# A change to a kernel

A Trainium2 kernel in Tile for eight cores. Each change is traced through the code before it is run; then its result is given, and at the end why.

## The inputs

From the reference program:

~~~python
kernel_name = 'mk_xattn_ffn_d1_seqx_r8_9e84fe'
~~~

The reference program's inputs, by name, type and shape, before any split over the cores:

~~~text
x: bfloat16 [4, 256, 256]
ctx_1024: bfloat16 [4, 256, 128]
L0_xattn_Wq: bfloat16 [256, 2048]
L0_xattn_Wk: bfloat16 [128, 2048]
L0_xattn_Wv: bfloat16 [128, 2048]
L0_xattn_Wo: bfloat16 [2048, 256]
L0_xattn_gq: bfloat16 [128]
L0_xattn_gk: bfloat16 [128]
L0_ffn_W_fc: bfloat16 [1024, 256]
L0_ffn_W_proj: bfloat16 [256, 1024]
~~~

## The kernel

This version passes the check below.

~~~python
import numpy as np
import concourse.bass as bass
import concourse.tile as tile
from concourse import mybir
from concourse.libnrt import (
    PhysicalAddress,
    get_dma_mask_from_physical,
    logical_to_physical_core_id,
)
F32 = mybir.dt.float32
BF16 = mybir.dt.bfloat16
ACT = mybir.ActivationFunctionType
OP = mybir.AluOpType
AX = mybir.AxisListType
ET = mybir.EngineType
ALL = ("core_a", "core_b", "hbm")
BATCH = ("core_a", "core_b")
REPS = float(np.sqrt(np.finfo(np.float32).eps))
MAGIC = 1.5 * 2.0 ** 23
BANK = {'pS00': 1,
 'pS01': 4,
 'pS02': 0,
 'pS03': 7,
 'pS10': 5,
 'pS11': 1,
 'pS12': 6,
 'pS13': 2,
 'pa00': 4,
 'pa01': 3,
 'pa02': 7,
 'pa10': 1,
 'pa11': 3,
 'pa12': 5,
 'pbk0': 5,
 'pbk1': 2,
 'pbk2': 6,
 'pbk3': 7,
 'pbq00': 1,
 'pbq01': 0,
 'pbq10': 5,
 'pbq11': 2,
 'pg': 6,
 'ph0': 1,
 'ph1': 2,
 'ph2': 3,
 'ph3': 4,
 'pk0': 5,
 'pk1': 0,
 'pk2': 1,
 'pk3': 3,
 'pks0': 5,
 'pks1': 1,
 'pn': 6,
 'po0': 4,
 'pq00': 2,
 'pq01': 6,
 'pq10': 0,
 'pq11': 4,
 'pqs00': 2,
 'pqs01': 6,
 'pqs10': 5,
 'pqs11': 1,
 'ps_c': 6,
 'pst': 7,
 'psw': 0,
 'psx0': 2,
 'psx1': 4,
 'psx2': 0,
 'pt00': 4,
 'pt01': 6,
 'pt02': 7,
 'pt10': 1,
 'pt11': 3,
 'pt12': 5,
 'pv00': 4,
 'pv01': 3,
 'pv10': 0,
 'pv11': 7,
 'pw': 7,
 'pxT': 7,
 'py': 5,
 'ra0': 0,
 'ra1': 1,
 'sn': 0}
GROUP = [list(range(8))]
P = 128
def input_shard_spec():
    return {
        "x": (BATCH, None, None),
        "ctx_1024": (BATCH, None, None),
        "L0_xattn_Wq": (None, "hbm"),
        "L0_xattn_Wk": (None, "hbm"),
        "L0_xattn_Wv": (None, "hbm"),
        "L0_xattn_Wo": ("hbm", None),
        "L0_ffn_W_fc": (ALL, None),
        "L0_ffn_W_proj": (None, ALL),
    }
def _peer(arm, rank):
    lg = arm.logical - arm.logical % 8 + rank
    phys = logical_to_physical_core_id(lg, arm.node_id_4, trn_type="TRN2")
    pa = PhysicalAddress.from_phys(phys)
    return pa, get_dma_mask_from_physical(arm.pa.phys, phys)
def _inc_to_rank0(rank):
    return 0 if rank == 0 else 16 if rank < 4 else 8
def kernel(tc, ins, outs):
    nc = tc.nc
    x, ctx = ins["x"], ins["ctx_1024"]
    Wq, Wk, Wv, Wo = (ins["L0_xattn_" + k] for k in ("Wq", "Wk", "Wv", "Wo"))
    gq, gk = ins["L0_xattn_gq"], ins["L0_xattn_gk"]
    Wfc, Wproj = ins["L0_ffn_W_fc"], ins["L0_ffn_W_proj"]
    out = outs[0]
    V, S, T, G = nc.vector, nc.scalar, nc.tensor, nc.gpsimd
    from contextlib import ExitStack
    with ExitStack() as es:
        sb = es.enter_context(tc.sbuf_pool(name="sb", bufs=1))
        pp = es.enter_context(tc.psum_pool(name="pp", bufs=1))
        def bank(name, shape, dt=F32):
            return pp.tile(shape, dt, name=name, tag="b%d" % BANK[name])
        def st(name, shape, dt=BF16):
            return sb.tile(shape, dt, name=name)
        x_sb = st("x_sb", [P, 2, 256])
        c_sb = st("c_sb", [P, 2, 128])
        wq_sb = st("wq_sb", [P, 2, 1024])
        wk_sb = st("wk_sb", [P, 1024])
        wv_sb = st("wv_sb", [P, 1024])
        wo_sb = st("wo_sb", [P, 8, 256])
        wf_sb = st("wf_sb", [P, 512])
        g_sb = st("g_sb", [P, 2])
        wg = st("wg", [P, 8, 512])
        wmine = st("wmine", [P, 512])
        recv = st("recv", [P, 256])
        part = st("part", [P, 256])
        gat = st("gat", [P, 8, 256])
        es.enter_context(tc.manual_schedule(
            engines={ET.PE, ET.Activation, ET.DVE, ET.Pool, ET.SP}))
        nc.sync.dma_start(out=c_sb[:], in_=ctx[0].rearrange("(c p) d -> p c d", p=P))
        S.dma_start(out=x_sb[:], in_=x[0].rearrange("(t p) d -> p t d", p=P))
        nc.sync.dma_start(out=wk_sb[:, 0:512], in_=Wk[:, 0:512])
        S.dma_start(out=wk_sb[:, 512:1024], in_=Wk[:, 512:1024])
        wqv = Wq.rearrange("(c p) n -> p c n", p=P)
        nc.sync.dma_start(out=wq_sb[:, :, 0:512], in_=wqv[:, :, 0:512])
        nc.sync.dma_start(out=wq_sb[:, :, 512:1024], in_=wqv[:, :, 512:1024])
        nc.sync.dma_start(out=wf_sb[:, 0:256], in_=Wfc[:, :])
        nc.sync.dma_start(out=wf_sb[:, 256:512].rearrange("p (t h) -> p t h", t=2),
                          in_=Wproj.rearrange("(t p) h -> p t h", p=P))
        S.preload_act_table_set("natural_log_exp_and_others")
        ident = st("ident", [P, P])
        ones = st("ones", [P, P])
        epsk = st("epsk", [P, 1], F32)
        epsr = st("epsr", [P, 1], F32)
        G.memset(ones[:], 1.0)
        G.affine_select(out=ident[:], in_=ones[:], pattern=[[-1, P]], compare_op=OP.is_equal,
                        fill=0.0, base=0, channel_multiplier=1)
        G.dma_start(out=g_sb[:, 0:1], in_=gq.rearrange("(p o) -> p o", o=1))
        G.dma_start(out=g_sb[:, 1:2], in_=gk.rearrange("(p o) -> p o", o=1))
        nc.sync.dma_start(out=wv_sb[:], in_=Wv[:, :])
        nc.sync.dma_start(out=wo_sb[:], in_=Wo.rearrange("(h p) n -> p h n", p=P))
        v_sb = st("v_sb", [P, 2, 8, 129])
        G.memset(v_sb[:, :, :, 128:129], 1.0)
        warm = st("warm", [P, 512])
        V.memset(warm[:], 0.0)
        V.memset(epsk[:], 1e-5)
        V.memset(epsr[:], REPS * 1e-5)
        V.memset(gat[:], 0.0)
        id256 = st("id256", [P, P])
        V.tensor_scalar(id256[:], ident[:], 1.0 / 256, None, OP.mult)
        half = nc.vector.partition_id() % 2
        cT = st("cT", [P, 256])
        pw = bank("pw", [P, 512])
        def spin(n):
            for _ in range(n):
                T.matmul(pw[:], warm[:, 0:P], warm[:], start=True, stop=True)
        spin(4)
        ps = bank("ps_c", [P, 256], BF16)
        for c in range(2):
            T.transpose(ps[:, c * P:(c + 1) * P], c_sb[:, c, :], ident[:])
        V.tensor_copy(cT[:], ps[:])
        spin(1)
        xsum = st("xsum", [P, 2], F32)
        xj = st("xj", [P, 2, 256])
        xn = st("xn", [P, 2, 256])
        for t in range(2):
            S.activation(xj[:, t, :], x_sb[:, t, :], ACT.Copy, accum_out=xsum[:, t:t + 1])
        for t in range(2):
            slot = 1 - half if t == 0 else half
            V.tensor_scalar(xn[:, bass.ds(slot, 1), :], x_sb[:, t:t + 1, :], 256.0, xsum[:, t:t + 1],
                            OP.mult, OP.subtract)
        xT = st("xT", [P, 2, 2, P])
        xss = st("xss", [P, 2], F32)
        kraw = st("kraw", [P, 8, 256])
        sqk = st("sqk", [P, 8, 256])
        kT = st("kT", [P, 8, 256])
        kg = st("kg", [P, 8, 256])
        qraw = st("qraw", [P, 2, 8, P])
        sqq = st("sqq", [P, 2, 8, P])
        qT = st("qT", [P, 2, 8, P])
        gg = st("gg", [P, 1], F32)
        rk = st("rk", [P, 2, 2, 4], F32)
        rkb = st("rkb", [P, 2, 2, 4])
        rq = st("rq", [P, 2, 8], F32)
        rqb = st("rqb", [P, 2, 8])
        pT = st("pT", [P, 2, 8, 2, P])
        on = st("on", [P, 2, 8, P])
        oT = st("oT", [P, 2, 8, P])
        rc = st("rc", [P, 2, 8], F32)
        QG = True
        HG = [[(0, 3), (3, 6), (6, 8)], [(0, 3), (3, 6), (6, 8)]]
        tl = {}
        def x_tr(t):
            psx = tl["psx", t] = bank("psx%d" % t, [P, 2, P], BF16)
            for c in range(2):
                T.transpose(psx[:, c, :], xn[:, t, c * P:(c + 1) * P], ident[:])
        def x_ev(t):
            V.tensor_copy(xT[:, t], tl["psx", t][:])
        def x_ss(t):
            V.tensor_tensor_reduce(xj[:, t, :], xn[:, t, :], xn[:, t, :], 0.5e-5,
                                   65536.0 * 128 * 1e-10, OP.mult, OP.add, xss[:, t:t + 1])
        def k_mm(j):
            pk = tl["pk", j] = bank("pk%d" % j, [P, 2, 256])
            for i in range(2):
                h = 2 * j + i
                T.matmul(pk[:, i, :], wk_sb[:, h * P:(h + 1) * P], cT[:], start=True, stop=True)
        def copy(dst, src, eng):
            if eng is S:
                S.copy(dst, src)
            else:
                V.tensor_copy(dst, src)
        def k_raw(j, eng):
            copy(kraw[:, 2 * j:2 * j + 2, :], tl["pk", j][:], eng)
        def k_sq(j, eng):
            hs = slice(2 * j, 2 * j + 2)
            eng.tensor_tensor(sqk[:, hs, :], kraw[:, hs, :], kraw[:, hs, :], OP.mult)
        def k_g(j, eng):
            hs = slice(2 * j, 2 * j + 2)
            if eng is V:
                V.tensor_scalar(kg[:, hs, :], kraw[:, hs, :], gg[:], None, OP.mult)
            else:
                G.tensor_tensor(kg[:, hs, :], kraw[:, hs, :],
                                gg[:].unsqueeze(2).broadcast_to([P, 2, 256]), OP.mult)
        def k_ss(j):
            a = j // 2
            if j % 2 == 0:
                tl["pks", a] = bank("pks%d" % a, [P, 2, 4])
            for h in (2 * j, 2 * j + 1):
                for c in range(2):
                    T.matmul(tl["pks", a][:, c, h % 4:h % 4 + 1], sqk[:, h, c * P:(c + 1) * P],
                             ones[:, 0:1], start=True, stop=True)
        def k_ln(a):
            S.activation(rk[:, a], tl["pks", a][:], ACT.Ln, bias=epsk[:], scale=1.0 / 128)
        def k_ex(a):
            S.activation(rkb[:, a], rk[:, a], ACT.Exp, scale=-0.5)
        def k_bt(j):
            pb = tl["pbk", j] = bank("pbk%d" % j, [P, 2, 256], BF16)
            for i in range(2):
                h = 2 * j + i
                for c in range(2):
                    T.transpose(pb[:, i, c * P:(c + 1) * P],
                                rkb[:, j // 2, c, h % 4:h % 4 + 1].broadcast_to([P, P]), ident[:])
        def k_scale(j):
            hs = slice(2 * j, 2 * j + 2)
            V.tensor_tensor(kT[:, hs, :], tl["pbk", j][:], kg[:, hs, :], OP.mult)
        def q_mm(t, g):
            pq = tl["pq", t, g] = bank("pq%d%d" % (t, g), [P, 4, P])
            for j in range(4):
                h = 4 * g + j
                for c in range(2):
                    T.matmul(pq[:, j, :], wq_sb[:, c, h * P:(h + 1) * P], xT[:, t, c, :],
                             start=c == 0, stop=c == 1)
        def q_raw(t, g, eng):
            copy(qraw[:, t, 4 * g:4 * g + 4, :], tl["pq", t, g][:], eng)
        def q_sq(t, g, eng):
            gs = slice(4 * g, 4 * g + 4)
            eng.tensor_tensor(sqq[:, t, gs, :], qraw[:, t, gs, :], qraw[:, t, gs, :], OP.mult)
        def q_ss(t, g):
            if ("pqs", t) not in tl or QG:
                tl["pqs", t] = tl["pqs", t, g] = bank("pqs%d%d" % (t, g), [P, 8])
            for h in range(4 * g, 4 * g + 4):
                T.matmul(tl["pqs", t][:, h:h + 1], sqq[:, t, h, :], ones[:, 0:1],
                         start=True, stop=True)
        def q_ln(t, g=None):
            hs = slice(0, 8) if g is None else slice(4 * g, 4 * g + 4)
            S.activation(rq[:, t, hs], tl["pqs", t, g or 0][:, hs], ACT.Ln, bias=xss[:, t:t + 1])
        def q_ex(t, g=None):
            hs = slice(0, 8) if g is None else slice(4 * g, 4 * g + 4)
            S.activation(rqb[:, t, hs], rq[:, t, hs], ACT.Exp, scale=-0.5)
        def q_bt(t, g):
            pb = tl["pbq", t, g] = bank("pbq%d%d" % (t, g), [P, 4, P], BF16)
            for j in range(4):
                T.transpose(pb[:, j, :], rqb[:, t, 4 * g + j:4 * g + j + 1].broadcast_to([P, P]),
                            ident[:])
        def q_scale(t, g):
            gs = slice(4 * g, 4 * g + 4)
            V.tensor_tensor(qT[:, t, gs, :], tl["pbq", t, g][:], qraw[:, t, gs, :], OP.mult)
        def v_mm(c, s):
            pv = tl["pv", c, s] = bank("pv%d%d" % (c, s), [P, 4, P])
            T.matmul(pv[:], cT[:, c * P:(c + 1) * P], wv_sb[:, s * 512:(s + 1) * 512],
                     start=True, stop=True)
        def v_ev(c, s, eng):
            copy(v_sb[:, c, 4 * s:4 * s + 4, 0:128], tl["pv", c, s][:], eng)
        def s_mm(t, j):
            pS = tl["pS", t, j] = bank("pS%d%d" % (t, j), [P, 2, 2, P])
            for i in range(2):
                h = 2 * j + i
                for c in range(2):
                    T.matmul(pS[:, i, c, :], kT[:, h, c * P:(c + 1) * P], qT[:, t, h, :],
                             start=True, stop=True)
        def s_exp(t, j):
            S.activation(pT[:, t, 2 * j:2 * j + 2], tl["pS", t, j][:], ACT.Exp)
        pe = st("pe", [P, 256])
        nmx = st("nmx", [P, 1], F32)
        def flag():
            G.tensor_tensor(gab[:], g_sb[:, 0:1], g_sb[:, 1:2], OP.mult)
            G.tensor_tensor(gab[:], gab[:], gab[:], OP.mult)
            G.tensor_reduce(gmx[:], gab[:], AX.C, OP.max)
            G.tensor_scalar(gflag[:], gmx[:], 25.0, None, OP.is_gt)
        def true_max(t):
            for h in range(8):
                sn = bank("sn", [P, 256])
                T.matmul(sn[:], qT[:, t, h, :], kT[:, h, :], start=True, stop=True)
                V.tensor_reduce(nmx[:], sn[:], AX.X, OP.max)
                V.tensor_scalar(nmx[:], nmx[:], -1.0, None, OP.mult)
                S.activation(pe[:], sn[:], ACT.Exp, bias=nmx[:])
                pn = bank("pn", [P, 2, P], BF16)
                for c in range(2):
                    T.transpose(pn[:, c, :], pe[:, c * P:(c + 1) * P], ident[:])
                V.tensor_copy(pT[:, t, h], pn[:])
        def av(t, k, tile=None):
            a, b = HG[t][k]
            pa = tl["pa", t, k] = tile or bank("pa%d%d" % (t, k), [P, b - a, 129])
            for h in range(a, b):
                for c in range(2):
                    T.matmul(pa[:, h - a, :], pT[:, t, h, c, :], v_sb[:, c, h, :],
                             start=c == 0, stop=c == 1)
        def o_rc(t, k):
            a, b = HG[t][k]
            V.reciprocal(rc[:, t, a:b], tl["pa", t, k][:, :, 128])
        def o_norm(t, k, eng):
            a, b = HG[t][k]
            pa = tl["pa", t, k]
            if eng is V:
                V.tensor_tensor(on[:, t, a:b, :], pa[:, :, 0:128],
                                rc[:, t, a:b].unsqueeze(2).broadcast_to([P, b - a, P]), OP.mult)
            else:
                for h in range(a, b):
                    S.activation(on[:, t, h, :], pa[:, h - a, 0:128], ACT.Copy,
                                 scale=rc[:, t, h:h + 1])
        def o_tr(t, k, tile=None):
            a, b = HG[t][k]
            pt = tl["pt", t, k] = tile or bank("pt%d%d" % (t, k), [P, b - a, P], BF16)
            for h in range(a, b):
                T.transpose(pt[:, h - a, :], on[:, t, h, :], ident[:])
        def o_ev(t, k, eng):
            a, b = HG[t][k]
            copy(oT[:, t, a:b, :], tl["pt", t, k][:], eng)
        def wo(k, tile=None):
            if k == 0:
                tl["po"] = tile or bank("po0", [P, 256])
            a, b = HG[0][k]
            for h in range(a, b):
                T.matmul(tl["po"][:], oT[:, 0, h, :], wo_sb[:, h, :], start=h == 0, stop=h == 7)
        def wot(k):
            a, b = HG[1][k]
            for h in range(a, b):
                for c in range(2):
                    T.matmul(tl["pxT"][:, c, :], wo_sb[:, h, c * P:(c + 1) * P], oT[:, 1, h, :],
                             start=False, stop=False)
        def wot_x():
            tl["pxT"] = bank("pxT", [P, 2, P])
            T.matmul(tl["pxT"][:], id256[:], xT[:, 1], start=True, stop=False)
        w3 = wf_sb[:].rearrange("p (g e) -> p g e", e=64)
        sc = st("sc", [P, 8], F32)
        scb = st("scb", [P, 8])
        rsc = st("rsc", [P, 8], F32)
        wr = st("wr", [P, 8, 64])
        wm = st("wm", [P, 1], F32)
        wt = st("wt", [P, 8, 64])
        wtf = wt[:].rearrange("p g e -> p (g e)")
        bc8 = [P, 8, 64]
        def w_scale():
            V.tensor_reduce(sc[:], w3, AX.X, OP.add, apply_absolute_value=True)
            V.tensor_scalar(scb[:], sc[:], 1.0 / 64, 1e-8, OP.mult, OP.max)
            V.reciprocal(rsc[:], scb[:])
        def w_ratio():
            G.tensor_tensor(wr[:], w3, rsc[:].unsqueeze(2).broadcast_to(bc8), OP.mult)
        def w_round():
            V.tensor_scalar(wr[:], wr[:], MAGIC, MAGIC, OP.add, OP.subtract)
            V.tensor_scalar(wr[:], wr[:], 1.0, -1.0, OP.min, OP.max)
        def w_mul():
            G.tensor_tensor(wt[:, 4:8], wr[:, 4:8],
                            scb[:, 4:8].unsqueeze(2).broadcast_to([P, 4, 64]), OP.mult)
        def w_cen():
            V.tensor_tensor_reduce(wt[:, 0:4], wr[:, 0:4],
                                   scb[:, 0:4].unsqueeze(2).broadcast_to([P, 4, 64]),
                                   1.0 / 256, 0.0, OP.mult, OP.add, wm[:])
            V.tensor_scalar(wt[:, 0:4], wt[:, 0:4], 256.0, wm[:], OP.mult, OP.subtract)
        def w_copy(eng):
            copy(wmine[:], tl["psw"][:], eng)
        def w_send():
            return cc.remote_dma_broadcast_einops(
                wg[:], wmine[:], remote_sem=cc.sems[0], repeat="R p f -> S p R f")
        def part_copy(eng):
            copy(part[:], tl["po"][:], eng)
        def part_send():
            for arm in tc.SwitchCoreId([ET.Pool], n=256):
                pa_, mask = _peer(arm, (arm.logical % 8) ^ 1)
                cc.remote_dma(recv[:], part[:], remote_sem=cc.sems[1], pid=pa_.pnc,
                              routing_id=pa_.rid, dma_engine_mask=mask)
            cc.wait_inc(cc.sems[1], 16, acquire=[recv[:]])
        def w_tr():
            psw = tl["psw"] = bank("psw", [P, 512], BF16)
            for i in range(4):
                T.transpose(psw[:, i * P:(i + 1) * P], wtf[:, i * P:(i + 1) * P], ident[:])
        gab = st("gab", [P, 1], F32)
        gmx = st("gmx", [1, 1], F32)
        gflag = st("gflag", [1, 1], mybir.dt.int32)
        cc = es.enter_context(tc.collective(
            replica_groups=GROUP, shared_outs=[wg[:], recv[:], gat[:]], sems=4))
        k_mm(1)
        k_mm(2)
        k_raw(1, S)
        x_tr(0)
        x_ss(1)
        k_raw(2, S)
        k_mm(3)
        flag()
        x_ev(0)
        x_tr(1)
        x_ss(0)
        k_raw(3, S)
        k_mm(0)
        k_sq(1, V)
        q_mm(0, 0)
        k_raw(0, S)
        V.tensor_tensor(gg[:], g_sb[:, 0:1], g_sb[:, 1:2], OP.mult)
        k_sq(2, G)
        x_ev(1)
        unsafe = nc.values_load(gflag[:], engines=[ET.PE, ET.Activation, ET.DVE],
                                min_val=0, max_val=1)
        q_mm(0, 1)
        k_sq(3, V)
        q_raw(0, 0, S)
        k_g(0, V)
        q_mm(1, 1)
        k_sq(0, V)
        q_raw(0, 1, S)
        q_mm(1, 0)
        k_g(2, G)
        q_sq(0, 0, V)
        q_raw(1, 1, S)
        k_ss(2)
        q_sq(0, 1, V)
        k_ss(3)
        v_mm(0, 1)
        v_mm(1, 1)
        k_ln(1)
        q_raw(1, 0, S)
        q_sq(1, 1, V)
        k_ss(0)
        k_g(1, G)
        k_ss(1)
        q_ss(0, 0)
        q_ss(0, 1)
        v_mm(0, 0)
        w_scale()
        k_ln(0)
        q_ss(1, 1)
        q_ln(0, 0)
        v_mm(1, 0)
        k_ex(0)
        k_ex(1)
        q_ln(0, 1)
        k_bt(1)
        k_g(3, G)
        q_ex(0, 0)
        q_ln(1, 1)
        k_bt(0)
        q_sq(1, 0, V)
        v_ev(1, 1, S)
        k_bt(2)
        k_scale(1)
        q_bt(0, 0)
        q_ex(1, 1)
        q_ex(0, 1)
        k_scale(0)
        v_ev(1, 0, S)
        w_ratio()
        k_bt(3)
        q_scale(0, 0)
        q_bt(1, 1)
        v_ev(0, 0, S)
        q_ss(1, 0)
        k_scale(3)
        q_bt(0, 1)
        s_mm(0, 0)
        q_scale(1, 1)
        q_ln(1, 0)
        s_mm(0, 1)
        q_ex(1, 0)
        k_scale(2)
        s_exp(0, 0)
        s_mm(1, 3)
        q_scale(0, 1)
        q_bt(1, 0)
        s_exp(0, 1)
        s_mm(1, 2)
        w_round()
        s_mm(0, 2)
        s_exp(1, 3)
        s_mm(0, 3)
        q_scale(1, 0)
        w_mul()
        av(0, 0)
        s_exp(0, 2)
        w_cen()
        s_mm(1, 0)
        v_ev(0, 1, S)
        s_mm(1, 1)
        o_rc(0, 0)
        w_tr()
        o_norm(0, 0, V)
        s_exp(0, 3)
        av(0, 1)
        w_copy(V)
        inc = w_send()
        s_exp(1, 0)
        o_tr(0, 0)
        av(0, 2)
        o_rc(0, 1)
        s_exp(1, 1)
        o_norm(0, 1, V)
        s_exp(1, 2)
        with tc.If(unsafe != 0):
            true_max(0)
            true_max(1)
            av(0, 0, bank("ra0", [P, HG[0][0][1] - HG[0][0][0], 129]))
            o_rc(0, 0)
            o_norm(0, 0, V)
            av(0, 1, bank("ra1", [P, HG[0][1][1] - HG[0][1][0], 129]))
            o_tr(0, 0, tl["pt", 0, 0])
            av(0, 2, tl["pa", 0, 2])
            o_rc(0, 1)
            o_norm(0, 1, V)
        av(1, 2)
        o_rc(0, 2)
        o_norm(0, 2, V)
        av(1, 0)
        o_ev(0, 0, S)
        o_tr(0, 1)
        o_tr(0, 2)
        o_rc(1, 0)
        o_rc(1, 2)
        av(1, 1)
        o_ev(0, 1, V)
        o_norm(1, 2, S)
        o_ev(0, 2, V)
        wo(0)
        o_rc(1, 1)
        o_norm(1, 0, S)
        wo(1)
        o_norm(1, 1, V)
        wo(2)
        o_tr(1, 2)
        o_tr(1, 0)
        part_copy(S)
        part_send()
        wot_x()
        o_ev(1, 2, V)
        o_tr(1, 1)
        o_ev(1, 0, V)
        wot(2)
        o_ev(1, 1, V)
        wot(0)
        wot(1)
        x2 = st("x2", [P, 256], F32)
        xT2 = st("xT2", [P, 2, P])
        xm = st("xm", [P, 1], F32)
        st2 = st("st2", [P, 1], F32)
        sx2 = st("sx2", [P, 2, P])
        mv2 = st("mv2", [P, 2], F32)
        be = st("be", [P, 1], F32)
        pxT = tl["pxT"]
        for c in range(2):
            T.matmul(pxT[:, c, :], recv[:, c * P:(c + 1) * P], ident[:], start=False, stop=c == 1)
        for c in range(2):
            S.copy(xT2[:, c], pxT[:, c])
        V.tensor_scalar(xm[:], xsum[:, bass.ds(half, 1)], 1.0 / 256, None, OP.mult)
        cc.wait_inc(cc.sems[0], inc, acquire=[wg[:]])
        rl = st("rl", [P, 8, P])
        h2 = st("h2", [P, 8, P])
        ph = [None] * 4
        def f1():
            for k in range(4):
                ph[k] = bank("ph%d" % k, [P, 2, P])
            steps = [(r, c) for r in range(8) for c in range(2)]
            steps.remove((2, 0))
            for r, c in [steps[0], (2, 0)] + steps[1:]:
                T.matmul(ph[r // 2][:, r % 2, :], wg[:, r, c * P:(c + 1) * P], xT2[:, c, :],
                         start=c == 0, stop=c == 1)
        def f2(a, b):
            for r in range(a, b):
                T.matmul(py[:], h2[:, r, :], wg[:, r, 256:512], start=r == 0, stop=r == 7)
        def qsum(a, b):
            for r in range(a, b):
                T.matmul(pst[:, 2:3], q4[:, r, :], ones[:, 0:1], start=r == 0, stop=r == 7)
        pst = bank("pst", [P, 3])
        q4 = st("q4", [P, 8, P])
        S.activation(sx2[:], xT2[:], ACT.Square, scale=16.0)
        f1()
        for c in range(2):
            T.matmul(pst[:, 0:1], xT2[:, c, :], ones[:, 0:1], start=c == 0, stop=c == 1)
        for c in range(2):
            T.matmul(pst[:, 1:2], sx2[:, c, :], ones[:, 0:1], start=c == 0, stop=c == 1)
        psx2 = bank("psx2", [P, 2, P], BF16)
        for c in range(2):
            T.transpose(psx2[:, c, :], xT2[:, c, :], ident[:])
        py = bank("py", [P, 256])
        for k in range(4):
            S.activation(rl[:, 2 * k:2 * k + 2, :], ph[k][:], ACT.Relu)
        rk_ = [rl[:, 2 * k:2 * k + 2, :] for k in range(4)]
        hk = [h2[:, 2 * k:2 * k + 2, :] for k in range(4)]
        qk = [q4[:, 2 * k:2 * k + 2, :] for k in range(4)]
        V.tensor_tensor(hk[0], rk_[0], rk_[0], OP.mult)
        G.tensor_tensor(qk[0], hk[0], hk[0], OP.mult)
        V.tensor_tensor(hk[1], rk_[1], rk_[1], OP.mult)
        V.tensor_copy(mv2[:], pst[:, 0:2])
        V.tensor_tensor(hk[2], rk_[2], rk_[2], OP.mult)
        V.tensor_tensor(hk[3], rk_[3], rk_[3], OP.mult)
        V.scalar_tensor_tensor(st2[:], mv2[:, 0:1], mv2[:, 0:1], mv2[:, 1:2], OP.mult, OP.subtract)
        S.activation(qk[1], hk[1], ACT.Square)
        S.activation(qk[2], hk[2], ACT.Square)
        V.tensor_tensor(qk[3], hk[3], hk[3], OP.mult)
        S.activation(be[:], st2[:], ACT.Square, bias=epsr[:], scale=-REPS / 65536)
        V.tensor_scalar(x2[:], psx2[:].rearrange("p c q -> p (c q)"), xm[:], None, OP.add)
        f2(0, 6)
        qsum(0, 4)
        f2(6, 7)
        qsum(4, 8)
        f2(7, 8)
        rf = st("rf", [P, 1], F32)
        S.activation(rf[:], pst[:, 2:3], ACT.Ln, bias=be[:], scale=1.0 / 1024)
        S.activation(rf[:], rf[:], ACT.Exp, scale=-0.5)
        V.scalar_tensor_tensor(gat[:, 0, :], py[:], rf[:], x2[:], OP.mult, OP.add)
        for arm in tc.SwitchCoreId([ET.Pool], n=256):
            rank = arm.logical % 8
            if rank == 0:
                cc.wait_inc(cc.sems[2], sum(map(_inc_to_rank0, range(4))), acquire=[gat[:, 1:4, :]])
                cc.wait_inc(cc.sems[3], sum(map(_inc_to_rank0, range(4, 8))),
                            acquire=[gat[:, 4:8, :]])
            else:
                pa_, mask = _peer(arm, 0)
                assert bin(mask).count("1") == _inc_to_rank0(rank)
                cc.remote_dma(gat[:, rank, :], gat[:, 0, :], remote_sem=cc.sems[2 + rank // 4], pid=pa_.pnc,
                              routing_id=pa_.rid, dma_engine_mask=mask)
        ov = out[:, :, :].flatten().rearrange("(r p d) -> p r d", p=P, d=256)
        nc.sync.dma_start(out=ov[:, 0:1, :], in_=gat[:, 0:1, :])
        nc.sync.dma_start(out=ov[:, 1:4, :], in_=gat[:, 1:4, :])
        S.dma_start(out=ov[:, 4:8, :], in_=gat[:, 4:8, :])
~~~

## The check

Each version is built for the chip and then run in the instruction-level simulator with its race detector on. The run must end, and the outputs must be finite and agree with the reference within bounds. A version can fail by a data race, a semaphore race, a deadlock, NaN or inf, wrong values, a read of memory that it has not written, or a refusal by the build. The simulator fills memory that was never written with NaN and refuses most reads of bytes that still belong to an earlier tile. Tile gives a tile its slot at its first write; tiles of one tag take their slots in the order in which the code first writes them, while other ready work may be reordered; a deadlock over slots is found when the kernel is built.

## Change 1, to the kernel above

~~~diff
--- before.py
+++ after.py
@@ -17,70 +17,64 @@
 BATCH = ("core_a", "core_b")
 REPS = float(np.sqrt(np.finfo(np.float32).eps))
 MAGIC = 1.5 * 2.0 ** 23
-BANK = {'pS00': 1,
- 'pS01': 4,
- 'pS02': 0,
- 'pS03': 7,
- 'pS10': 5,
- 'pS11': 1,
- 'pS12': 6,
- 'pS13': 2,
- 'pa00': 4,
- 'pa01': 3,
- 'pa02': 7,
- 'pa10': 1,
- 'pa11': 3,
- 'pa12': 5,
- 'pbk0': 5,
- 'pbk1': 2,
- 'pbk2': 6,
- 'pbk3': 7,
+BANK = {'pS0': 1,
+ 'pS1': 3,
+ 'pS2': 0,
+ 'pS3': 6,
+ 'pS4': 6,
+ 'pS5': 7,
+ 'pS6': 0,
+ 'pS7': 1,
+ 'pa00': 3,
+ 'pa01': 5,
+ 'pa02': 0,
+ 'pa10': 2,
+ 'pa11': 6,
+ 'pa12': 1,
  'pbq00': 1,
- 'pbq01': 0,
- 'pbq10': 5,
- 'pbq11': 2,
- 'pg': 6,
- 'ph0': 1,
- 'ph1': 2,
- 'ph2': 3,
- 'ph3': 4,
- 'pk0': 5,
+ 'pbq01': 7,
+ 'pbq10': 6,
+ 'pbq11': 4,
+ 'pg': 7,
+ 'ph0': 2,
+ 'ph1': 3,
+ 'ph2': 4,
+ 'ph3': 5,
+ 'pk0': 0,
  'pk1': 0,
- 'pk2': 1,
- 'pk3': 3,
- 'pks0': 5,
- 'pks1': 1,
- 'pn': 6,
- 'po0': 4,
+ 'pk2': 5,
+ 'pk3': 1,
+ 'pks0': 1,
+ 'pks1': 6,
+ 'pn': 7,
+ 'po0': 3,
  'pq00': 2,
- 'pq01': 6,
+ 'pq01': 3,
  'pq10': 0,
  'pq11': 4,
- 'pqs00': 2,
+ 'pqs00': 0,
  'pqs01': 6,
- 'pqs10': 5,
- 'pqs11': 1,
+ 'pqs10': 4,
+ 'pqs11': 4,
  'ps_c': 6,
- 'pst': 7,
- 'psw': 0,
+ 'pst': 0,
+ 'psw': 7,
  'psx0': 2,
- 'psx1': 4,
- 'psx2': 0,
- 'pt00': 4,
- 'pt01': 6,
- 'pt02': 7,
- 'pt10': 1,
- 'pt11': 3,
- 'pt12': 5,
- 'pv00': 4,
- 'pv01': 3,
+ 'psx1': 3,
+ 'psx2': 1,
+ 'pt00': 3,
+ 'pt01': 5,
+ 'pt02': 0,
+ 'pt10': 2,
+ 'pt11': 2,
+ 'pt12': 1,
+ 'pv00': 2,
+ 'pv01': 5,
  'pv10': 0,
- 'pv11': 7,
+ 'pv11': 3,
  'pw': 7,
- 'pxT': 7,
- 'py': 5,
- 'ra0': 0,
- 'ra1': 1,
+ 'pxT': 0,
+ 'py': 6,
  'sn': 0}
 GROUP = [list(range(8))]
 P = 128
@@ -193,9 +187,10 @@
         kg = st("kg", [P, 8, 256])
         qraw = st("qraw", [P, 2, 8, P])
         sqq = st("sqq", [P, 2, 8, P])
-        qT = st("qT", [P, 2, 8, P])
+        qT = st("qT", [P, 8, 2, P])
         gg = st("gg", [P, 1], F32)
         rk = st("rk", [P, 2, 2, 4], F32)
+        rke = st("rke", [P, 2, 2, 4], F32)
         rkb = st("rkb", [P, 2, 2, 4])
         rq = st("rq", [P, 2, 8], F32)
         rqb = st("rqb", [P, 2, 8])
@@ -248,17 +243,18 @@
         def k_ln(a):
             S.activation(rk[:, a], tl["pks", a][:], ACT.Ln, bias=epsk[:], scale=1.0 / 128)
         def k_ex(a):
-            S.activation(rkb[:, a], rk[:, a], ACT.Exp, scale=-0.5)
-        def k_bt(j):
-            pb = tl["pbk", j] = bank("pbk%d" % j, [P, 2, 256], BF16)
-            for i in range(2):
-                h = 2 * j + i
-                for c in range(2):
-                    T.transpose(pb[:, i, c * P:(c + 1) * P],
-                                rkb[:, j // 2, c, h % 4:h % 4 + 1].broadcast_to([P, P]), ident[:])
-        def k_scale(j):
-            hs = slice(2 * j, 2 * j + 2)
-            V.tensor_tensor(kT[:, hs, :], tl["pbk", j][:], kg[:, hs, :], OP.mult)
+            S.activation(rke[:, a], rk[:, a], ACT.Exp, scale=-0.5)
+        def k_scale():
+            V.tensor_copy(rkb[:], rke[:])
+            for j in range(4):
+                pb = bank("pn", [P, 2, 256], BF16)
+                for i in range(2):
+                    h = 2 * j + i
+                    for c in range(2):
+                        T.transpose(pb[:, i, c * P:(c + 1) * P],
+                                    rkb[:, j // 2, c, h % 4:h % 4 + 1].broadcast_to([P, P]), ident[:])
+                hs = slice(2 * j, 2 * j + 2)
+                V.tensor_tensor(kT[:, hs, :], pb[:], kg[:, hs, :], OP.mult)
         def q_mm(t, g):
             pq = tl["pq", t, g] = bank("pq%d%d" % (t, g), [P, 4, P])
             for j in range(4):
@@ -290,22 +286,21 @@
                             ident[:])
         def q_scale(t, g):
             gs = slice(4 * g, 4 * g + 4)
-            V.tensor_tensor(qT[:, t, gs, :], tl["pbq", t, g][:], qraw[:, t, gs, :], OP.mult)
+            V.tensor_tensor(qT[:, gs, t, :], tl["pbq", t, g][:], qraw[:, t, gs, :], OP.mult)
         def v_mm(c, s):
             pv = tl["pv", c, s] = bank("pv%d%d" % (c, s), [P, 4, P])
             T.matmul(pv[:], cT[:, c * P:(c + 1) * P], wv_sb[:, s * 512:(s + 1) * 512],
                      start=True, stop=True)
         def v_ev(c, s, eng):
             copy(v_sb[:, c, 4 * s:4 * s + 4, 0:128], tl["pv", c, s][:], eng)
-        def s_mm(t, j):
-            pS = tl["pS", t, j] = bank("pS%d%d" % (t, j), [P, 2, 2, P])
-            for i in range(2):
-                h = 2 * j + i
-                for c in range(2):
-                    T.matmul(pS[:, i, c, :], kT[:, h, c * P:(c + 1) * P], qT[:, t, h, :],
-                             start=True, stop=True)
-        def s_exp(t, j):
-            S.activation(pT[:, t, 2 * j:2 * j + 2], tl["pS", t, j][:], ACT.Exp)
+        def s_mm(h):
+            pS = tl["pS", h] = bank("pS%d" % h, [P, 2, 2, P])
+            for c in range(2):
+                T.matmul(pS[:, c], kg[:, h, c * P:(c + 1) * P], qT[:, h], start=True, stop=True)
+        def s_exp(h):
+            for c in range(2):
+                S.activation(pT[:, :, h, c, :], tl["pS", h][:, c], ACT.Exp,
+                             scale=rke[:, h // 4, c, h % 4:h % 4 + 1])
         pe = st("pe", [P, 256])
         nmx = st("nmx", [P, 1], F32)
         def flag():
@@ -316,7 +311,7 @@
         def true_max(t):
             for h in range(8):
                 sn = bank("sn", [P, 256])
-                T.matmul(sn[:], qT[:, t, h, :], kT[:, h, :], start=True, stop=True)
+                T.matmul(sn[:], qT[:, h, t, :], kT[:, h, :], start=True, stop=True)
                 V.tensor_reduce(nmx[:], sn[:], AX.X, OP.max)
                 V.tensor_scalar(nmx[:], nmx[:], -1.0, None, OP.mult)
                 S.activation(pe[:], sn[:], ACT.Exp, bias=nmx[:])
@@ -415,161 +410,149 @@
         gflag = st("gflag", [1, 1], mybir.dt.int32)
         cc = es.enter_context(tc.collective(
             replica_groups=GROUP, shared_outs=[wg[:], recv[:], gat[:]], sems=4))
-        k_mm(1)
-        k_mm(2)
-        k_raw(1, S)
+        k_mm(0)
+        k_mm(3)
+        k_raw(0, S)
         x_tr(0)
-        x_ss(1)
-        k_raw(2, S)
-        k_mm(3)
-        flag()
-        x_ev(0)
-        x_tr(1)
         x_ss(0)
         k_raw(3, S)
-        k_mm(0)
-        k_sq(1, V)
+        x_tr(1)
+        k_sq(0, G)
+        V.tensor_tensor(gg[:], g_sb[:, 0:1], g_sb[:, 1:2], OP.mult)
+        k_mm(1)
+        x_ev(0)
+        x_ev(1)
         q_mm(0, 0)
-        k_raw(0, S)
-        V.tensor_tensor(gg[:], g_sb[:, 0:1], g_sb[:, 1:2], OP.mult)
-        k_sq(2, G)
-        x_ev(1)
+        x_ss(1)
+        k_raw(1, S)
+        k_sq(3, V)
+        q_mm(0, 1)
         unsafe = nc.values_load(gflag[:], engines=[ET.PE, ET.Activation, ET.DVE],
                                 min_val=0, max_val=1)
-        q_mm(0, 1)
-        k_sq(3, V)
-        q_raw(0, 0, S)
-        k_g(0, V)
+        q_raw(0, 0, V)
+        k_sq(1, G)
+        q_mm(1, 0)
+        q_raw(0, 1, S)
+        k_ss(0)
         q_mm(1, 1)
-        k_sq(0, V)
-        q_raw(0, 1, S)
-        q_mm(1, 0)
+        q_sq(0, 0, V)
+        q_raw(1, 0, S)
+        q_sq(0, 1, V)
+        v_mm(1, 1)
+        k_g(0, G)
+        v_mm(0, 0)
+        q_raw(1, 1, S)
+        q_sq(1, 0, V)
+        q_ss(0, 0)
+        k_ss(1)
+        k_mm(2)
+        q_ln(0, 0)
+        k_ln(0)
+        q_sq(1, 1, V)
+        q_ss(1, 0)
+        q_ss(0, 1)
+        q_ex(0, 0)
+        v_mm(1, 0)
+        k_g(1, G)
+        q_ln(1, 0)
+        k_raw(2, V)
+        q_bt(0, 0)
+        q_ln(0, 1)
+        q_ex(1, 0)
+        q_ss(1, 1)
+        k_ex(0)
+        q_ex(0, 1)
+        q_bt(1, 0)
+        q_ln(1, 1)
+        q_scale(0, 0)
+        v_mm(0, 1)
+        q_ex(1, 1)
         k_g(2, G)
-        q_sq(0, 0, V)
-        q_raw(1, 1, S)
+        v_ev(1, 1, S)
+        q_scale(1, 0)
+        q_bt(0, 1)
+        w_scale()
+        v_ev(1, 0, S)
+        s_mm(3)
+        s_mm(0)
+        s_exp(3)
+        k_g(3, G)
+        q_bt(1, 1)
+        s_mm(1)
+        k_sq(2, V)
+        s_mm(2)
+        s_exp(0)
+        q_scale(1, 1)
         k_ss(2)
-        q_sq(0, 1, V)
         k_ss(3)
-        v_mm(0, 1)
-        v_mm(1, 1)
+        w_ratio()
+        q_scale(0, 1)
         k_ln(1)
-        q_raw(1, 0, S)
-        q_sq(1, 1, V)
-        k_ss(0)
-        k_g(1, G)
-        k_ss(1)
-        q_ss(0, 0)
-        q_ss(0, 1)
-        v_mm(0, 0)
-        w_scale()
-        k_ln(0)
-        q_ss(1, 1)
-        q_ln(0, 0)
-        v_mm(1, 0)
-        k_ex(0)
+        s_exp(2)
+        s_mm(5)
+        v_ev(0, 0, V)
+        s_mm(4)
+        s_mm(7)
         k_ex(1)
-        q_ln(0, 1)
-        k_bt(1)
-        k_g(3, G)
-        q_ex(0, 0)
-        q_ln(1, 1)
-        k_bt(0)
-        q_sq(1, 0, V)
-        v_ev(1, 1, S)
-        k_bt(2)
-        k_scale(1)
-        q_bt(0, 0)
-        q_ex(1, 1)
-        q_ex(0, 1)
-        k_scale(0)
-        v_ev(1, 0, S)
-        w_ratio()
-        k_bt(3)
-        q_scale(0, 0)
-        q_bt(1, 1)
-        v_ev(0, 0, S)
-        q_ss(1, 0)
-        k_scale(3)
-        q_bt(0, 1)
-        s_mm(0, 0)
-        q_scale(1, 1)
-        q_ln(1, 0)
-        s_mm(0, 1)
-        q_ex(1, 0)
-        k_scale(2)
-        s_exp(0, 0)
-        s_mm(1, 3)
-        q_scale(0, 1)
-        q_bt(1, 0)
-        s_exp(0, 1)
-        s_mm(1, 2)
+        flag()
+        s_exp(1)
         w_round()
-        s_mm(0, 2)
-        s_exp(1, 3)
-        s_mm(0, 3)
-        q_scale(1, 0)
+        s_mm(6)
+        s_exp(5)
+        w_cen()
         w_mul()
         av(0, 0)
-        s_exp(0, 2)
-        w_cen()
-        s_mm(1, 0)
-        v_ev(0, 1, S)
-        s_mm(1, 1)
+        s_exp(4)
+        av(1, 0)
+        v_ev(0, 1, V)
+        w_tr()
+        s_exp(7)
         o_rc(0, 0)
-        w_tr()
-        o_norm(0, 0, V)
-        s_exp(0, 3)
         av(0, 1)
         w_copy(V)
         inc = w_send()
-        s_exp(1, 0)
-        o_tr(0, 0)
-        av(0, 2)
-        o_rc(0, 1)
-        s_exp(1, 1)
-        o_norm(0, 1, V)
-        s_exp(1, 2)
+        s_exp(6)
         with tc.If(unsafe != 0):
+            k_scale()
             true_max(0)
             true_max(1)
-            av(0, 0, bank("ra0", [P, HG[0][0][1] - HG[0][0][0], 129]))
+            av(0, 0, tl["pa", 0, 0])
             o_rc(0, 0)
-            o_norm(0, 0, V)
-            av(0, 1, bank("ra1", [P, HG[0][1][1] - HG[0][1][0], 129]))
-            o_tr(0, 0, tl["pt", 0, 0])
-            av(0, 2, tl["pa", 0, 2])
-            o_rc(0, 1)
-            o_norm(0, 1, V)
+            av(0, 1, tl["pa", 0, 1])
+        o_norm(0, 0, V)
+        av(1, 1)
+        o_rc(0, 1)
+        o_rc(1, 0)
+        o_norm(1, 0, V)
+        av(0, 2)
+        o_norm(0, 1, S)
         av(1, 2)
         o_rc(0, 2)
+        o_tr(0, 0)
         o_norm(0, 2, V)
-        av(1, 0)
-        o_ev(0, 0, S)
+        o_ev(0, 0, V)
         o_tr(0, 1)
+        o_tr(1, 0)
+        o_rc(1, 1)
         o_tr(0, 2)
-        o_rc(1, 0)
+        o_ev(0, 1, S)
+        o_norm(1, 1, V)
+        wo(0)
+        o_ev(0, 2, S)
+        wo(1)
         o_rc(1, 2)
-        av(1, 1)
-        o_ev(0, 1, V)
-        o_norm(1, 2, S)
-        o_ev(0, 2, V)
-        wo(0)
-        o_rc(1, 1)
-        o_norm(1, 0, S)
-        wo(1)
-        o_norm(1, 1, V)
+        o_ev(1, 0, S)
+        o_norm(1, 2, V)
         wo(2)
+        o_tr(1, 1)
         o_tr(1, 2)
-        o_tr(1, 0)
         part_copy(S)
         part_send()
         wot_x()
+        o_ev(1, 1, S)
+        wot(0)
         o_ev(1, 2, V)
-        o_tr(1, 1)
-        o_ev(1, 0, V)
         wot(2)
-        o_ev(1, 1, V)
-        wot(0)
         wot(1)
         x2 = st("x2", [P, 256], F32)
         xT2 = st("xT2", [P, 2, P])
~~~

### Trace

1. The hunks in order.
 - `BANK`: the PSUM tags are renumbered; `pS00..pS13` become `pS0..pS7`, and `pbk*`, `ra0`, `ra1` go.
 - `qT` becomes [P, 8, 2, P]; a new SBUF tile `rke` [P, 2, 2, 4] fp32 (64 bytes per partition).
 - `k_ex` writes `rke`. `k_bt` goes, and `k_scale` becomes one routine that writes `rkb`, four `pn` tiles in b7, and `kT`.
 - `q_scale` writes `qT[:, gs, t, :]`; `s_mm(h)` uses `kg` and `qT[:, h]`; `s_exp(h)` uses `scale=rke[...]`.
 - `true_max` indexes `qT[:, h, t, :]`.
 - The issue list is reordered: `flag()`, `nc.values_load`, the bank users and the body of `tc.If` all move.
 - Semaphores and the remote sends are unchanged in form.

2. Shapes in the score path. `T.matmul(pS[:, c], kg[:, h, c * P:(c + 1) * P], qT[:, h], ...)` has a 128x128 stationary operand and a 2x128 = 256-column moving operand. `pS` is [P, 2, 2, P] fp32 = 2048 bytes, one bank, and each half is written once with `start=True`. No accumulation is carried between the halves, so clearing bits at c=1 does not harm the data at c=0. The axes of `pS` are now (c, t, query), and `pT[:, :, h, c, :]` has axes (t, query), which matches `pS[:, c]`. Closed.

3. Does the scale still mean the same thing? Key positions lie on the partitions of `pS`, so the key's inverse norm is a per-partition factor. For h=0 the operand is `rke[:, 0, 0, 0:1]`; for h=5, c=1 it is `rke[:, 1, 1, 1:2]`; for h=7 it is `rke[:, 1, c, 3:4]`. `k_ss` put head h, chunk c in `pks[a][:, c, h % 4]` with a = h // 4, and `k_ln` and `k_ex` keep that layout. ScalarE takes a [P,1] scale by pointer. The factor moved from `kT` into the exponential, which is equal mathematically. Closed.

4. Writers before first reads. `k_ex(0)` precedes `s_exp(3)`, the first reader of `rke[:, 0]`. `k_ex(1)` precedes `s_exp(5)`, the first reader of `rke[:, 1]`. `kg` for heads 0..3 comes from `k_g(0)` and `k_g(1)` before `s_mm(3)`; `k_g(2)` and `k_g(3)` precede `s_mm(5)`. `gg` is written before `k_g(0, G)`. `q_scale(0,0)` and `q_scale(1,0)` precede `s_mm(3)`; `q_scale(1,1)` and `q_scale(0,1)` precede `s_mm(5)`. `k_sq(2, V)` precedes `k_ss(2)`. These close.

5. Slots, one per tag. Could a bank's next tile be first written before the last read of the previous tile is issued, giving a cycle?
 - b0: pk0 (`k_raw(0)`), pk1 (`k_raw(1)`), pq10 (`q_raw(1,0)`), pqs00 (`q_ln(0,0)`), pv10 (`v_ev(1,0)`), pS2 (`s_exp(2)`), pS6 (`s_exp(6)`), sn within the If, pa02 (`o_norm(0,2)`), pt02 (`o_ev(0,2)`), pxT, pst. Each reader is issued before the next writer.
 - b1: pk3, pks0 (`k_ln(0)`), pbq00 (`q_scale(0,0)`), pS0 (`s_exp(0)`), pS7 (`s_exp(7)`), pa12 (`o_norm(1,2)`), pt12, psx2. In order.
 - b2: psx0, pq00, pv00 (`v_ev(0,0)`), pa10 (`o_norm(1,0)`), pt10 (`o_ev(1,0)`), pt11, ph0. In order.
 - b3: psx1, pq01, pv11 (`v_ev(1,1)`), pS1 (`s_exp(1)`), pa00 (`o_norm(0,0)` after the If), pt00, po0, ph1. In order.
 - b4: pq11, pqs10, pqs11, pbq11, ph2. b5: pk2, pv01, pa01, pt01, ph3. In order.
 - b6: ps_c, pqs01, pbq10, pS3, pks1, pS4, pa11, py. `s_exp(3)` precedes `k_ss(2)`, and `k_ln(1)` precedes `s_mm(4)`. In order.
 - b7: pw, pbq01 (`q_scale(0,1)`), pS5 (`s_exp(5)`), psw (`w_copy`), pn. In order.
 No slot cycle is found.

6. Next, `gflag`. Its only writer is in `flag()`: `G.tensor_scalar(gflag[:], gmx[:], 25.0, None, OP.is_gt)`. Its only reader is `unsafe = nc.values_load(gflag[:], engines=[ET.PE, ET.Activation, ET.DVE], min_val=0, max_val=1)`. In the kernel before the change, `flag()` stood after the third `k_mm`, well ahead of the load. Does the new list keep that order?

7. The new list runs `q_mm(0, 0)`, `x_ss(1)`, `k_raw(1, S)`, `k_sq(3, V)`, `q_mm(0, 1)`, then `unsafe = nc.values_load(...)`, then `q_raw(0, 0, V)`. `flag()` comes far later, after `k_ex(1)` and before `s_exp(1)`. The old `flag()` line is removed, and the second hunk's definition is only a `def`. No memset, DMA or collective writes `gflag`; `gflag = st("gflag", [1, 1], mybir.dt.int32)` only names the tile.

8. Can the dependency tracking rescue this? Tile records accesses as the code issues them. When the load is issued there is no earlier write to `gflag`, hence no edge from `flag()` to the load; the later write gains an edge the other way, waiting for the reader. `tc.If(unsafe != 0)` comes after `flag()`, but it tests the registers already loaded and does not read the tile again. Manual scheduling covers PE, Activation and DVE, so the three loads stay early in their streams. The load therefore reads four bytes that nothing has written, on every core. A slot is given only at the first write, so the tile may not even have one when the load is issued; either way it is a read of unwritten bytes.

9. Could it be harmless? The simulator fills such memory with NaN and the check fails a read of unwritten memory. A NaN pattern as int32 is also outside `min_val=0, max_val=1`. Not closed: this fails.

10. The If body briefly. `k_scale` writes `kT` before `true_max` reads it, and `av(0,0)` and `av(0,1)` rewrite live tiles. `av(1, 0)` is issued before the If and not repeated inside, so a taken branch would leave `pa10` built from the unguarded `pT`. That is a second fault, which matters only when the flag is truly set; whether the inputs set it is not shown.

11. Rest of the list. `o_norm(0,0,V)` after the If uses `rc` from the `o_rc(0,0)` before it. `wo(0)` waits on `o_ev(0,0)`, and `wo(2)` follows `o_ev(0,2)`. `wot_x` comes first on `pxT` with `start=True`; since that matmul covers all 256 columns, the later `start=False` matmuls of `wot` accumulate in any order. `w_cen` and `w_mul` write separate halves of `wt` before `w_tr`. These close.

12. Weighing. The scores, scales and bank order hold together. The load of `gflag` ahead of its only writer is certain on every schedule, and comes earlier than the stale `pa10`, which is conditional. The forecast is a failure by reading memory never written. A smaller possibility is that the build itself refuses a tile read before it has a slot.

Verdict before the run: it reads memory that it has not written, or goes out of bounds (chance of passing: 4 in 100).

### Result

The version read memory that it had not written, or went out of bounds.

~~~text
concourse.bass_interp.WorkerFailure: Worker process crashed during simulation: 1 (exit code 1), 2 (exit code 1), 3 (exit code 1), 4 (exit code 1), 5 (exit code 1), 6 (exit code 1), 7 (exit code 1), 8 (exit code 1)
Worker 1 raised RuntimeError: Attempt to read data for sbuf tensor gflag_192 (id: 59) accessed memory that's uninitialized
(The other workers' errors are in this exception's `raised`, and on stderr.)
~~~

## Trying a fix

Steps 6 to 8 found this: `gflag_192` (id: 59), reported by worker 1, is the tile `nc.values_load` reads before `flag()`. The load must follow its writer; directly before `tc.If` keeps the late flag. Step 10's stale `pa10` is mended too: `av(1, 0)` moves behind the If.

~~~diff
--- before.py
+++ after.py
@@ -428,6 +428,4 @@
         k_sq(3, V)
         q_mm(0, 1)
-        unsafe = nc.values_load(gflag[:], engines=[ET.PE, ET.Activation, ET.DVE],
-                                min_val=0, max_val=1)
         q_raw(0, 0, V)
         k_sq(1, G)
@@ -504,5 +502,4 @@
         av(0, 0)
         s_exp(4)
-        av(1, 0)
         v_ev(0, 1, V)
         w_tr()
@@ -513,4 +510,6 @@
         inc = w_send()
         s_exp(6)
+        unsafe = nc.values_load(gflag[:], engines=[ET.PE, ET.Activation, ET.DVE],
+                                min_val=0, max_val=1)
         with tc.If(unsafe != 0):
             k_scale()
@@ -521,4 +520,5 @@
             av(0, 1, tl["pa", 0, 1])
         o_norm(0, 0, V)
+        av(1, 0)
         av(1, 1)
         o_rc(0, 1)
~~~

The load now waits for `G.tensor_scalar(gflag[:], ...)`, which, like all the work it waits behind, is issued ahead of the load, so no cyclic wait arises. `pa10` is first written after `v_ev(0, 0, V)` has read `pv00` in b2, and `o_rc(1, 0)` still follows it. No tile or space is added. The remaining risk is a fault that the early crash hid, such as a race in the reordered list or a numerical bound missed by the new score scaling. Chance of passing: 86 in 100.

The patched version passed the check.

The run confirms that the load behind its writer passes; the patched version was not run on a chip. It cures the fault: the branch now tests the computed flag. The `av(1, 0)` hunk was not tested alone, and no output shows whether the branch was taken, so its mend rests on the code. Given up are the place of `av(1, 0)` ahead of the If and the early load.

## Why change 1 failed

The rule that decides the case is that most reads of a tile, this register load among them, must be issued after a write of the same bytes of that tile. It comes from the check, and from the fact that dependencies follow the order in which the code issues accesses. In the original kernel `flag()` stood before the load, and that order protected it.

A chip would be harmed as well, by the code: stale SBUF bytes would choose the branch, and the guard would not depend on the gains. What those bytes would hold is not run.

The trace in hindsight. The forecast was right, by the true cause. Steps 6 to 8 decided it: one writer, one reader, reversed.

The bank lists of step 5 recount correctly against the new `BANK` and issue order. Step 7 has one slip: `def flag():` is a context line of the fourth hunk, not of the second. Its argument does not rest on that number.

Step 8 left open whether the tile had a slot at the load. The result shows that the build did not refuse the read and that the simulation reached it. Step 10's finding holds by the code: `av(1, 0)` stood before the If and was not repeated inside. The patched version issues it once, behind the If, after `true_max(1)` has rewritten `pT` where the branch is taken.

To carry over. When a reordering moves the routine that computes a runtime flag, check that every `values_load` of that flag is still issued after its writer, not merely that the `tc.If` is.
